# A change to a kernel

A Trainium2 kernel in raw Bass. Each change is traced through the code before it is run; then its result is given, and at the end why.

## The inputs

From the reference program:

~~~python
kernel_name = 'mk_dlrm_tower_d1_rec_r8_0af57e'
~~~

The reference program's inputs, by name, type and shape:

~~~text
r_bottom_mlp_out: float32 [2048, 128]
ids: int32 [2048, 27]
tbl_0: float32 [1000, 128]
tbl_1: float32 [12500, 128]
tbl_2: float32 [1250, 128]
tbl_3: float32 [125000, 128]
tbl_4: float32 [1000, 128]
tbl_5: float32 [12500, 128]
tbl_6: float32 [1250, 128]
tbl_7: float32 [1250, 128]
tbl_8: float32 [1000, 128]
tbl_9: float32 [12500, 128]
tbl_10: float32 [12500, 128]
tbl_11: float32 [12500, 128]
tbl_12: float32 [1000, 128]
tbl_13: float32 [1250, 128]
tbl_14: float32 [1000, 128]
tbl_15: float32 [1000, 128]
tbl_16: float32 [12500, 128]
tbl_17: float32 [12500, 128]
tbl_18: float32 [1250, 128]
tbl_19: float32 [12500, 128]
tbl_20: float32 [1250, 128]
tbl_21: float32 [1250, 128]
tbl_22: float32 [1250, 128]
tbl_23: float32 [1000, 128]
tbl_24: float32 [1250, 128]
tbl_25: float32 [1250, 128]
tbl_26: float32 [1000, 128]
W_top1: float32 [607, 512]
b_top1: float32 [512]
W_top2: float32 [512, 256]
b_top2: float32 [256]
W_top3: float32 [256, 1]
~~~

## The kernel

This version passes the check below.

~~~python
import concourse.bass as bass
from concourse import mybir
from contextlib import ExitStack
B = 2048
F = 27
D = 128
VOCAB = [1000, 12500, 1250, 125000, 1000, 12500, 1250, 1250, 1000, 12500, 12500, 12500, 1000, 1250,
         1000, 1000, 12500, 12500, 1250, 12500, 1250, 1250, 1250, 1000, 1250, 1250, 1000]
N1, N2 = 512, 256
PAIRS = F * (F - 1) // 2
ROWS = 125
SMALLEST = [f for f in range(F) if VOCAB[f] == 8 * ROWS]
NEXT = [f for f in range(F) if VOCAB[f] == 10 * ROWS]
HOT_TABLES = SMALLEST[:2] + NEXT[:1] + SMALLEST[2:]
HOT = len(HOT_TABLES)
GATHERED_TABLES = [f for f in range(F) if f not in HOT_TABLES]
GATHERED = len(GATHERED_TABLES)
ORDER = HOT_TABLES + GATHERED_TABLES
CHUNKS = [VOCAB[f] // ROWS for f in HOT_TABLES]
HALF = 128
HALVES = B // HALF
TILE = 2 * HALF
WINDOW = 4
WIDE = WINDOW * HALF
OWN = [[0, 1, 2], [3, 4], [5, 6], [7, 8]]
PARTS = 2
PIECE = 2
PIECES = [n // PIECE for n in CHUNKS]
MASKS = 8
SLOTS = 3
STAGES = 3
PAD = 32
PACK = 2
GRAM_ROWS = (PACK - 1) * PAD + F - 1
COLUMNS = 64
STRIPS = 128 // COLUMNS
STRIP = 16
SET = STRIPS * STRIP
SETS = HALF // SET
X_CHUNKS = 3
WEIGHT_LOADS = 6 + X_CHUNKS
SPLIT = 112
def spread(count, most):
    n = -(-count // most)
    sizes = [count // n + (i < count % n) for i in range(n)]
    return [(sum(sizes[:i]), size) for i, size in enumerate(sizes)]
GROUPS = spread(GATHERED, 4)
NG = len(GROUPS)
RING = 2 * NG
BLOCKS = [(F - X_CHUNKS - 3 * r, F - 1 - 3 * r) for r in range(-(-(F - 1) // X_CHUNKS))]
BLOCK_ROW = [sum(n for _, n in BLOCKS[:r]) for r in range(len(BLOCKS))]
X_ROWS = [sum(n for i, n in BLOCKS if i + c > 0) for c in range(X_CHUNKS)]
assert max(X_ROWS) <= 128
LAST = HALVES - 1
TILES = HALVES // 2
UNITS = TILES + 1
BANKS = 3
def used(n, b):
    return (n - b + BANKS - 1) // BANKS
LOOKUPS = [(k, 0, m + 1) for m in range(WINDOW) for k in OWN[m]]
FRONT = len(LOOKUPS)
AFTER = []
for h in range(LAST):
    AFTER.append([len(LOOKUPS) + i for i in range(len(OWN[h % WINDOW]))])
    LOOKUPS += [(k, h + 1, min(WINDOW, LAST - h)) for k in OWN[h % WINDOW]]
PIECES_OF = [PIECES[k] for k, _, _ in LOOKUPS]
EARLY = FRONT - NG
CASTS = [list(range(FRONT + 3, AFTER[1][1] + 1))]
for h in range(1, LAST):
    late = AFTER[h][2:] + (AFTER[h + 1][:2] if h + 1 < LAST else [])
    CASTS.append(late)
def pieces_to(n):
    return sum(PIECES_OF[:n])
def owner(piece):
    return max(n for n in range(len(LOOKUPS)) if pieces_to(n) <= piece)
FRONT_ORDER = [("lookup", n) for n in range(EARLY)]
for g in range(NG):
    FRONT_ORDER += [("transpose", 0, g), ("lookup", EARLY + g)]
FILLS = list(FRONT_ORDER)
for h in range(HALVES):
    if h > 0:
        FILLS += [("transpose", h, g) for g in range(NG)]
    if h < LAST:
        FILLS += [("lookup", n) for n in AFTER[h]]
NUMBER = {what: n for n, what in enumerate(FILLS)}
def transpose_fill(h, g):
    return NUMBER["transpose", h, g]
def lookup_fill(n):
    return NUMBER["lookup", n]
def on_scalar(fill):
    return fill < len(FRONT_ORDER) or fill % 2 == 1
def unit_columns(u):
    if u < TILES - 1:
        return u % 2, 0, TILE
    return (TILES - 1) % 2, (u - TILES + 1) * HALF, HALF
def build(nc, tables, idx_d, hot_ids_d, bottom_d, w1_d, wa_d, wb_d, b1_d, w2_d, b2_d, w3_d, ident_d, rowid_d, out_d):
    fp32, fp16, i32 = mybir.dt.float32, mybir.dt.float16, mybir.dt.int32
    f32r = mybir.dt.float32r
    ALU = mybir.AluOpType
    ACT = mybir.ActivationFunctionType
    ctx = ExitStack()
    with ctx:
        def sb(name, shape, dt):
            return ctx.enter_context(nc.sbuf_tensor(name, shape, dt))
        def ps(name, shape):
            return ctx.enter_context(nc.psum_tensor(name, shape, fp32))
        def sem(name):
            return ctx.enter_context(nc.semaphore(name))
        idx = sb("idx", [128, HALVES, GATHERED], i32)
        rows = sb("rows", [128, 2, GATHERED * D], fp32)
        eT = sb("eT", [128, HALF, PAD], fp32)
        eH = sb("eH", [128, HOT, WIDE], fp32)
        pairs = sb("pairs", [128, (F - 1) * HALF], fp32)
        x = sb("x", [128, 2, 2, X_CHUNKS * HALF], fp32)
        bottom = sb("bottom", [128, 2, TILE], fp32)
        parts = [sb(f"parts{k}", [128, PARTS, CHUNKS[k] * D], f32r) for k in range(HOT)]
        mask = sb("mask", [128, MASKS, PIECE, WIDE], f32r)
        hot_i = sb("hot_i", [128, 2, WIDE], i32)
        hot_f = sb("hot_f", [128, SLOTS, WIDE], fp16)
        rowid = sb("rowid", [128, 8 + 10], fp32)
        ident = sb("ident", [128, 128], fp32)
        w1 = sb("w1", [128, X_CHUNKS + 1, N1], fp32)
        w2 = sb("w2", [128, N1 // 128, N2], fp32)
        w3 = sb("w3", [128, N2 // 128], fp32)
        b1 = sb("b1", [128, N1 // 128], fp32)
        b2 = sb("b2", [128, N2 // 128], fp32)
        h1 = sb("h1", [128, N1 // 128, TILE], fp32)
        wb = h1[:, 0:N1 // TILE, :].rearrange("p m s -> p (m s)")
        h2 = sb("h2", [128, N2 // 128, TILE], fp32)
        y = sb("y", [1, TILE], fp32)
        col_bank = [ps(f"col_bank{b}", [128, 512]) for b in range(BANKS)]
        gram_bank = [ps(f"gram_bank{b}", [128, STRIP // PACK, 32 * PACK]) for b in range(BANKS)]
        mlp_bank = [ps(f"mlp_bank{b}", [128, 2, TILE]) for b in range(2)]
        idx_loaded = sem("idx_loaded")
        gathered = [sem(f"gathered{s}") for s in range(RING)]
        rowid_loaded = sem("rowid_loaded")
        ident_loaded = sem("ident_loaded")
        weights_loaded = sem("weights_loaded")
        w1_summed = sem("w1_summed")
        pads_cleared = sem("pads_cleared")
        table_loaded = [sem(f"table_loaded{s}") for s in range(STAGES)]
        high_made = sem("high_made")
        low_made = sem("low_made")
        hot_ids_loaded = [sem(f"hot_ids_loaded{s}") for s in range(2)]
        hot_ids_cast = sem("hot_ids_cast")
        masks_made = sem("masks_made")
        masks_used = sem("masks_used")
        col_full = [sem(f"col_full{b}") for b in range(BANKS)]
        col_copied = [sem(f"col_copied{b}") for b in range(BANKS)]
        hot_copied = sem("hot_copied")
        gram_full = [sem(f"gram_full{b}") for b in range(BANKS)]
        gram_copied = [sem(f"gram_copied{b}") for b in range(BANKS)]
        x_loaded = [sem(f"x_loaded{p}") for p in range(2)]
        bottom_loaded = [sem(f"bottom_loaded{p}") for p in range(2)]
        l1_full = sem("l1_full")
        h1_made = sem("h1_made")
        l2_full = sem("l2_full")
        h2_made = sem("h2_made")
        l3_full = sem("l3_full")
        y_made = sem("y_made")
        y_stored = sem("y_stored")
        def rows_of(h, g):
            first, size = GROUPS[g]
            return rows[:, h % 2, first * D:(first + size) * D]
        def stage_of(k):
            at = k % STAGES * 8 * D
            return pairs[:, at:at + CHUNKS[k] * D]
        def row_of(k, c):
            at = c if CHUNKS[k] == 8 else 8 + c
            return rowid[0:ROWS, at:at + 1]
        def gathered_count(h, g):
            n = h * NG + g
            return 16 * sum(GROUPS[k % NG][1] for k in range(n % RING, n + 1, RING))
        def transposed(h, g):
            n = transpose_fill(h, g)
            return eT[:, :, HOT + GROUPS[g][0]:HOT + GROUPS[g][0] + GROUPS[g][1]], \
                col_bank[n % BANKS][:, 0:GROUPS[g][1] * HALF].rearrange("p (f s) -> p s f", s=HALF)
        def looked_up(n):
            k, _, wide = LOOKUPS[n]
            first = (WINDOW - wide) * HALF if n < FRONT else 0
            return eH[:, k, first:first + wide * HALF], col_bank[lookup_fill(n) % BANKS][:, 0:wide * HALF]
        def pairs_of(s, t, j):
            a = s * SET + t * STRIP
            return pairs[0:F - 1, :].rearrange("p (g s) -> p g s", s=HALF)[:, :, a + j:a + STRIP:PACK]
        def gram_of(b, t, j):
            row = COLUMNS * t + PAD * j
            return gram_bank[b][row:row + F - 1, :, j * (F - 1):(j + 1) * (F - 1)].rearrange("p q g -> p g q")
        def x_block(h, r):
            (i, n), row = BLOCKS[r], BLOCK_ROW[r]
            c = max(0, 1 - i)
            return x[row:row + n, h // 2 % 2, h % 2, c * HALF:X_CHUNKS * HALF], \
                pairs[0:n, (i + c - 1) * HALF:(i + X_CHUNKS - 1) * HALF]
        def layer1_out(u, m):
            if u == TILES:
                return col_bank[m // 2][:, m % 2 * HALF:(m % 2 + 1) * HALF]
            _, at, size = unit_columns(u)
            return mlp_bank[m // 2][:, m % 2, at:at + size]
        def layer2_out(u, m):
            if u == TILES:
                return col_bank[2][:, m * HALF:(m + 1) * HALF]
            _, at, size = unit_columns(u)
            return mlp_bank[0][:, m, at:at + size]
        def layer3_out(u):
            if u == TILES:
                return gram_bank[0][0:1, :, :].rearrange("p q g -> p (q g)")[:, 0:HALF]
            _, _, size = unit_columns(u)
            return mlp_bank[1][0:1, 0, 0:size]
        block = ctx.enter_context(nc.Block())
        @block.gpsimd
        def _(pool):
            pool.wait_ge(idx_loaded, 16)
            for h in range(HALVES):
                for g, (first, size) in enumerate(GROUPS):
                    before = h * NG + g - RING
                    if before >= 0:
                        n = transpose_fill(before // NG, before % NG)
                        pool.wait_ge(col_full[n % BANKS], n // BANKS + 1)
                    for i in range(size):
                        f = first + i
                        pool.indirect_dma_start(
                            out=rows_of(h, g)[:, i * D:(i + 1) * D], out_offset=None, in_=tables[GATHERED_TABLES[f]],
                            in_offset=bass.IndirectOffsetOnAxis(ap=idx[:, h, f:f + 1], axis=0),
                        ).then_inc(gathered[(h * NG + g) % RING], 16)
        @block.sync
        def _(sp):
            def load_table(k):
                src = tables[HOT_TABLES[k]].rearrange("(p c) d -> p (c d)", c=CHUNKS[k])
                for a, b in ((0, SPLIT), (SPLIT, ROWS)):
                    sp.dma_start(stage_of(k)[a:b, :], src[a:b, :]).then_inc(table_loaded[k % STAGES], 16)
            def load_hot_ids(n):
                _, _, wide = LOOKUPS[n]
                if n >= 2:
                    sp.wait_ge(hot_ids_cast, n - 1)
                src = hot_ids_d[n:n + 1, 0:wide * HALF]
                sp.dma_start(hot_i[:, n % 2, 0:wide * HALF], src.broadcast_to([128, wide * HALF]))\
                    .then_inc(hot_ids_loaded[n % 2], 16)
            def load_bottom(t):
                if t >= 2:
                    sp.wait_ge(l1_full, 2 * (t - 1))
                sp.dma_start(bottom[:, t % 2, :], bottom_d[:, t * TILE:(t + 1) * TILE]).then_inc(bottom_loaded[t % 2], 16)
            def load_x(h, blocks):
                for b in range(BANKS):
                    sp.wait_ge(gram_copied[b], STRIPS * used((h + 1) * SETS, b))
                for r in blocks:
                    out, src = x_block(h, r)
                    sp.dma_start(out, src).then_inc(x_loaded[h % 2], 16)
            def store_y(t):
                sp.wait_ge(y_made, UNITS if t == TILES - 1 else t + 1)
                sp.dma_start(out_d[:, t * TILE:(t + 1) * TILE], y[:, :]).then_inc(y_stored, 16)
            sp.dma_start(idx[:, :, :].rearrange("p h f -> p (h f)"), idx_d).then_inc(idx_loaded, 16)
            load_table(0)
            load_hot_ids(0)
            sp.dma_start(rowid[:, :], rowid_d).then_inc(rowid_loaded, 16)
            load_table(1)
            load_hot_ids(1)
            load_table(2)
            sp.dma_start(ident[:, :], ident_d).then_inc(ident_loaded, 16)
            for k in range(STAGES, HOT):
                load_hot_ids(k - 1)
                sp.wait_ge(low_made, k - STAGES + 1)
                load_table(k)
            load_hot_ids(HOT - 1)
            load_hot_ids(FRONT)
            sp.dma_start(w1[:, X_CHUNKS, :], wa_d).then_inc(weights_loaded, 16)
            sp.dma_start(wb, wb_d).then_inc(weights_loaded, 16)
            for c in range(X_CHUNKS):
                sp.dma_start(w1[0:X_ROWS[c], c, :], w1_d[0:X_ROWS[c], c * N1:(c + 1) * N1]).then_inc(weights_loaded, 16)
            sp.dma_start(w2[:, :, :], w2_d.rearrange("(c p) n -> p c n", p=128)).then_inc(weights_loaded, 16)
            sp.dma_start(w3[:, :], w3_d).then_inc(weights_loaded, 16)
            sp.dma_start(b1[:, :], b1_d).then_inc(weights_loaded, 16)
            sp.dma_start(b2[:, :], b2_d).then_inc(weights_loaded, 16)
            for n in range(FRONT + 1, CASTS[0][-1] + 1):
                load_hot_ids(n)
            for h in range(HALVES):
                for n in CASTS[h] if h < LAST else ():
                    if n + 2 < len(LOOKUPS):
                        load_hot_ids(n + 2)
                if h % 2 == 0:
                    load_bottom(h // 2)
                    if h >= 4:
                        store_y(h // 2 - 2)
                if h == LAST:
                    store_y(TILES - 2)
                load_x(h, range(0, len(BLOCKS), 2) if h == LAST else range(len(BLOCKS)))
            store_y(TILES - 1)
            sp.wait_ge(y_stored, 16 * TILES)
        @block.scalar
        def _(act):
            def cast_ids(n):
                _, _, wide = LOOKUPS[n]
                act.wait_ge(hot_ids_loaded[n % 2], 16 * (n // 2) + 16)
                if n >= SLOTS:
                    act.wait_ge(masks_made, pieces_to(n - SLOTS + 1))
                nc.scalar.activation(hot_f[:, n % SLOTS, 0:wide * HALF], hot_i[:, n % 2, 0:wide * HALF], ACT.Copy)\
                    .then_inc(hot_ids_cast, 1)
            def make_high(k):
                act.wait_ge(table_loaded[k % STAGES], 32 * (k // STAGES) + 32)
                nc.scalar.activation(parts[k][0:ROWS, 0, :], stage_of(k)[0:ROWS, :], ACT.Copy).then_inc(high_made, 1)
            def copy_lookup(n):
                fill = lookup_fill(n)
                if on_scalar(fill):
                    act.wait_ge(col_full[fill % BANKS], fill // BANKS + 1)
                    out, src = looked_up(n)
                    nc.scalar.activation(out, src, ACT.Copy).then_inc(col_copied[fill % BANKS], 1)
            def copy_transposed(h, g):
                fill = transpose_fill(h, g)
                if on_scalar(fill):
                    act.wait_ge(col_full[fill % BANKS], fill // BANKS + 1)
                    out, src = transposed(h, g)
                    nc.scalar.activation(out, src, ACT.Copy).then_inc(col_copied[fill % BANKS], 1)
            def place_hot(h, m):
                at, first, last = (h - m - 1) % WINDOW * HALF, OWN[m][0], OWN[m][-1] + 1
                return nc.scalar.activation(eT[:, :, first:last].rearrange("p s f -> p f s"),
                                            eH[:, first:last, at:at + HALF], ACT.Copy)
            def place_early(h):
                for b in range(BANKS):
                    act.wait_ge(gram_full[b], used(h * SETS, b))
                for m in range(WINDOW):
                    if m != (h - 1) % WINDOW:
                        place_hot(h, m)
            def place_late(h):
                for n in AFTER[h - 1]:
                    fill = lookup_fill(n)
                    act.wait_ge(col_copied[fill % BANKS], fill // BANKS + 1)
                place_hot(h, (h - 1) % WINDOW).then_inc(hot_copied, 1)
            def copy_pairs(h):
                if h > 0:
                    act.wait_ge(x_loaded[(h - 1) % 2], 16 * len(BLOCKS) * ((h - 1) // 2 + 1))
                else:
                    act.wait_ge(low_made, HOT)
                for s in range(SETS):
                    n = h * SETS + s
                    act.wait_ge(gram_full[n % BANKS], n // BANKS + 1)
                    for j in range(PACK):
                        last = nc.scalar.activation(pairs_of(s, 1, j), gram_of(n % BANKS, 1, j), ACT.Copy)
                    last.then_inc(gram_copied[n % BANKS], 1)
            def relu1(u, b):
                _, at, size = unit_columns(u)
                act.wait_ge(l1_full, 2 * u + b + 1)
                if u == 0 and b == 0:
                    act.wait_ge(w1_summed, 1)
                for m in range(2 * b, 2 * b + 2):
                    last = nc.scalar.activation(h1[:, m, at:at + size], layer1_out(u, m), ACT.Relu, bias=b1[:, m:m + 1])
                last.then_inc(h1_made, 1)
            def relu2(u):
                _, at, size = unit_columns(u)
                act.wait_ge(l2_full, u + 1)
                for m in range(2):
                    last = nc.scalar.activation(h2[:, m, at:at + size], layer2_out(u, m), ACT.Relu, bias=b2[:, m:m + 1])
                last.then_inc(h2_made, 1)
            def copy_y(u):
                _, at, size = unit_columns(u)
                act.wait_ge(l3_full, u + 1)
                if u > 0:
                    act.wait_ge(y_stored, 16 * min(u, TILES - 1))
                nc.scalar.activation(y[0:1, at:at + size], layer3_out(u), ACT.Copy).then_inc(y_made, 1)
            for k in range(FRONT):
                make_high(k)
                cast_ids(k)
                if k - 2 >= EARLY:
                    copy_transposed(0, k - 2 - EARLY)
                if k >= 2:
                    copy_lookup(k - 2)
            cast_ids(FRONT)
            copy_transposed(0, NG - 2)
            copy_lookup(FRONT - 2)
            cast_ids(FRONT + 1)
            copy_transposed(0, NG - 1)
            copy_lookup(FRONT - 1)
            for b in range(BANKS):
                act.wait_ge(col_copied[b], used(len(FRONT_ORDER), b))
            for m in range(WINDOW):
                last = place_hot(0, m)
            last.then_inc(hot_copied, 1)
            cast_ids(FRONT + 2)
            act.wait_ge(weights_loaded, 16 * WEIGHT_LOADS)
            copy_pairs(0)
            for n in CASTS[0]:
                cast_ids(n)
            place_early(1)
            for n in AFTER[0]:
                copy_lookup(n)
            place_late(1)
            for h in range(1, HALVES):
                for n in CASTS[h] if h < LAST else ():
                    cast_ids(n)
                for g in range(NG):
                    copy_transposed(h, g)
                    if g == 2 and h % 2 == 0 and h >= 4:
                        copy_y(h // 2 - 2)
                    if h == LAST:
                        if g == 1:
                            relu1(TILES - 2, 1)
                        if g == 2:
                            relu2(TILES - 2)
                        if g == 3:
                            copy_y(TILES - 2)
                if h % 2 == 1 and 3 <= h < LAST:
                    relu1(h // 2 - 1, 1)
                if h < LAST:
                    copy_lookup(AFTER[h][0])
                copy_pairs(h)
                if h < LAST:
                    place_early(h + 1)
                    for n in AFTER[h][1:]:
                        copy_lookup(n)
                    place_late(h + 1)
                if h % 2 == 0 and h >= 2:
                    relu1(h // 2 - 1, 0)
                if h % 2 == 1 and 3 <= h < LAST:
                    relu2(h // 2 - 1)
            for b in range(BANKS):
                act.wait_ge(gram_copied[b], STRIPS * used(HALVES * SETS, b))
            for r in range(1, len(BLOCKS), 2):
                out, src = x_block(LAST, r)
                nc.scalar.dma_start(out, src).then_inc(x_loaded[LAST % 2], 16)
            for u in range(TILES - 1, UNITS):
                relu1(u, 0)
                relu1(u, 1)
            for u in range(TILES - 1, UNITS):
                relu2(u)
            for u in range(TILES - 1, UNITS):
                copy_y(u)
        @block.vector
        def _(dve):
            nc.vector.memset(eT[:, :, F:PAD], 0.0).then_inc(pads_cleared, 1)
            def make_masks(n, part=slice(None)):
                k, _, wide = LOOKUPS[n]
                dve.wait_ge(hot_ids_cast, n + 1)
                for c in range(PIECES_OF[n])[part]:
                    piece = pieces_to(n) + c
                    if piece >= MASKS:
                        old = owner(piece - MASKS)
                        at = piece - MASKS - pieces_to(old)
                        if at < PIECES_OF[old] - 1:
                            dve.wait_ge(masks_used, pieces_to(old) - old + at + 1)
                        else:
                            fill = lookup_fill(old)
                            dve.wait_ge(col_full[fill % BANKS], fill // BANKS + 1)
                    for i in range(PIECE):
                        last = nc.vector.tensor_scalar(
                            mask[0:ROWS, piece % MASKS, i, 0:wide * HALF], hot_f[0:ROWS, n % SLOTS, 0:wide * HALF],
                            row_of(k, c * PIECE + i), None, ALU.is_equal)
                    last.then_inc(masks_made, 1)
            def copy_lookup(n):
                fill = lookup_fill(n)
                if not on_scalar(fill):
                    dve.wait_ge(col_full[fill % BANKS], fill // BANKS + 1)
                    dve.wait_ge(hot_copied, LOOKUPS[n][1])
                    out, src = looked_up(n)
                    nc.vector.tensor_copy(out, src).then_inc(col_copied[fill % BANKS], 1)
            def copy_transposed(h, g):
                fill = transpose_fill(h, g)
                if not on_scalar(fill):
                    dve.wait_ge(col_full[fill % BANKS], fill // BANKS + 1)
                    out, src = transposed(h, g)
                    nc.vector.tensor_copy(out, src).then_inc(col_copied[fill % BANKS], 1)
            def copy_pairs(h):
                if h > 0:
                    dve.wait_ge(x_loaded[(h - 1) % 2], 16 * len(BLOCKS) * ((h - 1) // 2 + 1))
                for s in range(SETS):
                    n = h * SETS + s
                    dve.wait_ge(gram_full[n % BANKS], n // BANKS + 1)
                    for j in range(PACK):
                        last = nc.vector.tensor_copy(pairs_of(s, 0, j), gram_of(n % BANKS, 0, j))
                    last.then_inc(gram_copied[n % BANKS], 1)
            dve.wait_ge(rowid_loaded, 16)
            for k in range(HOT):
                dve.wait_ge(high_made, k + 1)
                nc.vector.tensor_tensor(parts[k][0:ROWS, 1, :], stage_of(k)[0:ROWS, :],
                                        parts[k][0:ROWS, 0, :].bitcast(fp32), ALU.subtract).then_inc(low_made, 1)
                make_masks(k)
            a, b, c = AFTER[0]
            make_masks(a)
            copy_pairs(0)
            make_masks(b)
            copy_lookup(a)
            make_masks(c)
            copy_lookup(b)
            dve.wait_ge(weights_loaded, 16 * WEIGHT_LOADS)
            nc.vector.tensor_tensor(w1[:, X_CHUNKS, :], w1[:, X_CHUNKS, :], wb, ALU.add).then_inc(w1_summed, 1)
            make_masks(AFTER[1][0])
            copy_lookup(c)
            make_masks(AFTER[1][1])
            for h in range(1, HALVES):
                for g in range(NG):
                    copy_transposed(h, g)
                if h == LAST:
                    copy_pairs(h)
                elif len(AFTER[h]) == 3:
                    a, b, c = AFTER[h]
                    make_masks(c, slice(0, PIECES_OF[c] - 1))
                    copy_lookup(a)
                    copy_pairs(h)
                    make_masks(c, slice(PIECES_OF[c] - 1, PIECES_OF[c]))
                    copy_lookup(b)
                    make_masks(AFTER[h + 1][0])
                    copy_lookup(c)
                    make_masks(AFTER[h + 1][1])
                else:
                    a, b = AFTER[h]
                    if h + 1 < LAST:
                        make_masks(AFTER[h + 1][0])
                    copy_lookup(a)
                    copy_pairs(h)
                    if h + 1 < LAST:
                        make_masks(AFTER[h + 1][1])
                    copy_lookup(b)
        @block.tensor
        def _(pe):
            def fill_free(fill):
                if fill >= BANKS:
                    pe.wait_ge(col_copied[fill % BANKS], fill // BANKS)
            def look_up(n):
                k, _, wide = LOOKUPS[n]
                fill = lookup_fill(n)
                fill_free(fill)
                if n < FRONT:
                    pe.wait_ge(low_made, k + 1)
                for c in range(CHUNKS[k]):
                    piece = pieces_to(n) + c // PIECE
                    if c % PIECE == 0:
                        pe.wait_ge(masks_made, piece + 1)
                    for part in range(PARTS):
                        last = nc.tensor.matmul(
                            col_bank[fill % BANKS][:, 0:wide * HALF], parts[k][0:ROWS, part, c * D:(c + 1) * D],
                            mask[0:ROWS, piece % MASKS, c % PIECE, 0:wide * HALF], start=(c == 0 and part == 0),
                            stop=(c == CHUNKS[k] - 1 and part == PARTS - 1))
                    if c == CHUNKS[k] - 1:
                        last.then_inc(col_full[fill % BANKS], 1)
                    elif c % PIECE == PIECE - 1:
                        last.then_inc(masks_used, 1)
            def transpose(h, g):
                fill = transpose_fill(h, g)
                pe.wait_ge(gathered[(h * NG + g) % RING], gathered_count(h, g))
                fill_free(fill)
                for i in range(GROUPS[g][1]):
                    last = nc.tensor.transpose(col_bank[fill % BANKS][:, i * HALF:(i + 1) * HALF],
                                               rows_of(h, g)[:, i * D:(i + 1) * D], ident[:, :])
                last.then_inc(col_full[fill % BANKS], 1)
            def multiply_pairs(h):
                for fill in (transpose_fill(h, NG - 2), transpose_fill(h, NG - 1)):
                    pe.wait_ge(col_copied[fill % BANKS], fill // BANKS + 1)
                pe.wait_ge(hot_copied, h + 1)
                for s in range(SETS):
                    n = h * SETS + s
                    if n >= BANKS:
                        pe.wait_ge(gram_copied[n % BANKS], STRIPS * (n // BANKS))
                    for q in range(STRIP // PACK):
                        for t in range(STRIPS):
                            a = s * SET + t * STRIP + q * PACK
                            last = nc.tensor.matmul(
                                gram_bank[n % BANKS][COLUMNS * t:COLUMNS * t + GRAM_ROWS, q, 0:PACK * (F - 1)],
                                eT[:, a:a + PACK, :].rearrange("p s f -> p (s f)")[:, 0:GRAM_ROWS],
                                eT[:, a:a + PACK, 1:F], start=True, stop=True)
                    last.then_inc(gram_full[n % BANKS], 1)
            def layer1(u, blocks):
                buf, at, size = unit_columns(u)
                for m in blocks:
                    if m == 0:
                        for half in ((0, 1) if u < TILES - 1 else (u - TILES + 1,)):
                            pe.wait_ge(x_loaded[half], 16 * len(BLOCKS) * (min(u, TILES - 1) + 1))
                        pe.wait_ge(bottom_loaded[buf], 16 * (min(u, TILES - 1) // 2 + 1))
                        if 0 < u < TILES:
                            pe.wait_ge(h2_made, u)
                    if m == 2 and 0 < u < TILES:
                        pe.wait_ge(y_made, u)
                    nc.tensor.matmul(layer1_out(u, m), w1[:, X_CHUNKS, m * 128:(m + 1) * 128], bottom[:, buf, at:at + size],
                                     start=True, stop=False)
                    for c in range(X_CHUNKS):
                        k = X_ROWS[c]
                        last = nc.tensor.matmul(layer1_out(u, m).rearrange("p (h s) -> p h s", s=HALF),
                                                w1[0:k, c, m * 128:(m + 1) * 128],
                                                x[0:k, buf, at // HALF:(at + size) // HALF, c * HALF:(c + 1) * HALF],
                                                start=False, stop=(c == X_CHUNKS - 1))
                    if m % 2 == 1:
                        last.then_inc(l1_full, 1)
            def layer2(u):
                _, at, size = unit_columns(u)
                pe.wait_ge(h1_made, 2 * u + 2)
                for m in range(N2 // 128):
                    for c in range(N1 // 128):
                        last = nc.tensor.matmul(layer2_out(u, m), w2[:, c, m * 128:(m + 1) * 128],
                                                h1[:, c, at:at + size], start=(c == 0), stop=(c == N1 // 128 - 1))
                last.then_inc(l2_full, 1)
            def layer3(u):
                _, at, size = unit_columns(u)
                pe.wait_ge(h2_made, u + 1)
                for c in range(N2 // 128):
                    last = nc.tensor.matmul(layer3_out(u), w3[:, c:c + 1], h2[:, c, at:at + size],
                                            start=(c == 0), stop=(c == N2 // 128 - 1))
                last.then_inc(l3_full, 1)
            for what, *which in FRONT_ORDER:
                if what == "lookup":
                    look_up(*which)
                else:
                    if which[1] == 0:
                        pe.wait_ge(ident_loaded, 16)
                    transpose(*which)
            pe.wait_ge(pads_cleared, 1)
            multiply_pairs(0)
            for n in AFTER[0]:
                look_up(n)
            for h in range(1, LAST):
                transpose(h, 0)
                transpose(h, 1)
                if h % 2 == 0 and h >= 4:
                    layer3(h // 2 - 2)
                if h % 2 == 1 and h >= 3:
                    layer1(h // 2 - 1, [3])
                for g in range(2, NG):
                    transpose(h, g)
                look_up(AFTER[h][0])
                multiply_pairs(h)
                for n in AFTER[h][1:]:
                    look_up(n)
                if h == 1:
                    pe.wait_ge(weights_loaded, 16 * WEIGHT_LOADS)
                    pe.wait_ge(w1_summed, 1)
                if h % 2 == 0 and h >= 2:
                    layer1(h // 2 - 1, range(3))
                if h % 2 == 1 and h >= 3:
                    layer2(h // 2 - 1)
            transpose(LAST, 0)
            transpose(LAST, 1)
            layer1(TILES - 2, [3])
            transpose(LAST, 2)
            layer2(TILES - 2)
            transpose(LAST, 3)
            layer3(TILES - 2)
            transpose(LAST, 4)
            multiply_pairs(LAST)
            layer1(TILES - 1, range(4))
            layer1(TILES, range(4))
            layer2(TILES - 1)
            layer2(TILES)
            layer3(TILES - 1)
            layer3(TILES)
def kernel(**inputs):
    import numpy as np
    import concourse.bacc as bacc
    from concourse.bass_utils import run_bass_kernel_spmd
    nc = bacc.Bacc("TRN2", target_bir_lowering=False, num_devices=1)
    arrays = {}
    def put(name, a):
        a = np.ascontiguousarray(a)
        arrays[name] = a
        return nc.dram_tensor(name, a.shape, mybir.dt.from_np(a.dtype), kind="ExternalInput").ap()
    ids = np.asarray(inputs["ids"])
    w_top1 = np.asarray(inputs["W_top1"])
    w1_pairs = np.zeros((max(X_ROWS), X_CHUNKS, N1), w_top1.dtype)
    for (first, n), row in zip(BLOCKS, BLOCK_ROW):
        for i in range(max(first, 1), first + X_CHUNKS):
            for j in range(i):
                a, b = max(ORDER[i], ORDER[j]), min(ORDER[i], ORDER[j])
                w1_pairs[row + j, i - first] = w_top1[D + a * (a - 1) // 2 + b]
    hot_ids = np.zeros((len(LOOKUPS), WIDE), ids.dtype)
    for n, (k, first, wide) in enumerate(LOOKUPS):
        hot_ids[n, 0:wide * HALF] = ids[first * HALF:(first + wide) * HALF, HOT_TABLES[k]]
    row_ids = [np.arange(128 * c, dtype=np.float32).reshape(128, c) for c in (8, 10)]
    tables = [put(f"in_tbl_{f}", inputs[f"tbl_{f}"]) for f in range(F)]
    args = [
        put("in_gather_ids", ids[:, GATHERED_TABLES].reshape(HALVES, HALF, GATHERED).transpose(1, 0, 2).reshape(HALF, -1)),
        put("in_hot_ids", hot_ids),
        put("in_bottom", np.asarray(inputs["r_bottom_mlp_out"]).T),
        put("in_w1_pairs", w1_pairs.reshape(-1, X_CHUNKS * N1)),
        put("in_w1_bottom_a", w_top1[0:D]),
        put("in_w1_bottom_b", w_top1[D + PAIRS:]),
        put("in_b1", np.asarray(inputs["b_top1"]).reshape(N1 // 128, 128).T),
        put("in_w2", inputs["W_top2"]),
        put("in_b2", np.asarray(inputs["b_top2"]).reshape(N2 // 128, 128).T),
        put("in_w3", np.asarray(inputs["W_top3"]).reshape(N2 // 128, 128).T),
        put("in_identity", np.eye(128, dtype=np.float32)),
        put("in_row_of_chunk", np.concatenate(row_ids, axis=1)),
    ]
    out = nc.dram_tensor("out_y", (1, B), mybir.dt.float32, kind="ExternalOutput").ap()
    build(nc, tables, *args, out)
    r = run_bass_kernel_spmd(nc, [arrays], core_ids=[0])
    return r.results[0]["out_y"].reshape(B, 1)
~~~

## The check

Each version is built for the chip and then run in the instruction-level simulator with its race detector on. The run must end, and the outputs must be finite and agree with the reference within bounds. A version can fail by a data race, a semaphore race, a deadlock, NaN or inf, wrong values, a read of memory that it has not written, or a refusal by the build. The simulator fills memory that was never written with NaN and refuses most reads of bytes that still belong to an earlier tile.

## Change 1, to the kernel above

~~~diff
--- before.py
+++ after.py
@@ -10,8 +10,7 @@
 PAIRS = F * (F - 1) // 2
 ROWS = 125
 SMALLEST = [f for f in range(F) if VOCAB[f] == 8 * ROWS]
-NEXT = [f for f in range(F) if VOCAB[f] == 10 * ROWS]
-HOT_TABLES = SMALLEST[:2] + NEXT[:1] + SMALLEST[2:]
+HOT_TABLES = SMALLEST
 HOT = len(HOT_TABLES)
 GATHERED_TABLES = [f for f in range(F) if f not in HOT_TABLES]
 GATHERED = len(GATHERED_TABLES)
@@ -22,7 +21,7 @@
 TILE = 2 * HALF
 WINDOW = 4
 WIDE = WINDOW * HALF
-OWN = [[0, 1, 2], [3, 4], [5, 6], [7, 8]]
+OWN = [[0, 1], [2, 3], [4, 5], [6, 7]]
 PARTS = 2
 PIECE = 2
 PIECES = [n // PIECE for n in CHUNKS]
@@ -117,7 +116,7 @@
         mask = sb("mask", [128, MASKS, PIECE, WIDE], f32r)
         hot_i = sb("hot_i", [128, 2, WIDE], i32)
         hot_f = sb("hot_f", [128, SLOTS, WIDE], fp16)
-        rowid = sb("rowid", [128, 8 + 10], fp32)
+        rowid = sb("rowid", [128, 8], fp32)
         ident = sb("ident", [128, 128], fp32)
         w1 = sb("w1", [128, X_CHUNKS + 1, N1], fp32)
         w2 = sb("w2", [128, N1 // 128, N2], fp32)
@@ -166,8 +165,7 @@
             at = k % STAGES * 8 * D
             return pairs[:, at:at + CHUNKS[k] * D]
         def row_of(k, c):
-            at = c if CHUNKS[k] == 8 else 8 + c
-            return rowid[0:ROWS, at:at + 1]
+            return rowid[0:ROWS, c:c + 1]
         def gathered_count(h, g):
             n = h * NG + g
             return 16 * sum(GROUPS[k % NG][1] for k in range(n % RING, n + 1, RING))
@@ -269,7 +267,7 @@
             sp.dma_start(w3[:, :], w3_d).then_inc(weights_loaded, 16)
             sp.dma_start(b1[:, :], b1_d).then_inc(weights_loaded, 16)
             sp.dma_start(b2[:, :], b2_d).then_inc(weights_loaded, 16)
-            for n in range(FRONT + 1, CASTS[0][-1] + 1):
+            for n in range(FRONT + 1, FRONT + 5):
                 load_hot_ids(n)
             for h in range(HALVES):
                 for n in CASTS[h] if h < LAST else ():
@@ -470,33 +468,21 @@
                 nc.vector.tensor_tensor(parts[k][0:ROWS, 1, :], stage_of(k)[0:ROWS, :],
                                         parts[k][0:ROWS, 0, :].bitcast(fp32), ALU.subtract).then_inc(low_made, 1)
                 make_masks(k)
-            a, b, c = AFTER[0]
+            a, b = AFTER[0]
             make_masks(a)
             copy_pairs(0)
             make_masks(b)
             copy_lookup(a)
-            make_masks(c)
-            copy_lookup(b)
             dve.wait_ge(weights_loaded, 16 * WEIGHT_LOADS)
             nc.vector.tensor_tensor(w1[:, X_CHUNKS, :], w1[:, X_CHUNKS, :], wb, ALU.add).then_inc(w1_summed, 1)
             make_masks(AFTER[1][0])
-            copy_lookup(c)
+            copy_lookup(b)
             make_masks(AFTER[1][1])
             for h in range(1, HALVES):
                 for g in range(NG):
                     copy_transposed(h, g)
                 if h == LAST:
                     copy_pairs(h)
-                elif len(AFTER[h]) == 3:
-                    a, b, c = AFTER[h]
-                    make_masks(c, slice(0, PIECES_OF[c] - 1))
-                    copy_lookup(a)
-                    copy_pairs(h)
-                    make_masks(c, slice(PIECES_OF[c] - 1, PIECES_OF[c]))
-                    copy_lookup(b)
-                    make_masks(AFTER[h + 1][0])
-                    copy_lookup(c)
-                    make_masks(AFTER[h + 1][1])
                 else:
                     a, b = AFTER[h]
                     if h + 1 < LAST:
@@ -657,7 +643,6 @@
     hot_ids = np.zeros((len(LOOKUPS), WIDE), ids.dtype)
     for n, (k, first, wide) in enumerate(LOOKUPS):
         hot_ids[n, 0:wide * HALF] = ids[first * HALF:(first + wide) * HALF, HOT_TABLES[k]]
-    row_ids = [np.arange(128 * c, dtype=np.float32).reshape(128, c) for c in (8, 10)]
     tables = [put(f"in_tbl_{f}", inputs[f"tbl_{f}"]) for f in range(F)]
     args = [
         put("in_gather_ids", ids[:, GATHERED_TABLES].reshape(HALVES, HALF, GATHERED).transpose(1, 0, 2).reshape(HALF, -1)),
@@ -671,7 +656,7 @@
         put("in_b2", np.asarray(inputs["b_top2"]).reshape(N2 // 128, 128).T),
         put("in_w3", np.asarray(inputs["W_top3"]).reshape(N2 // 128, 128).T),
         put("in_identity", np.eye(128, dtype=np.float32)),
-        put("in_row_of_chunk", np.concatenate(row_ids, axis=1)),
+        put("in_row_of_chunk", np.arange(128 * 8, dtype=np.float32).reshape(128, 8)),
     ]
     out = nc.dram_tensor("out_y", (1, B), mybir.dt.float32, kind="ExternalOutput").ap()
     build(nc, tables, *args, out)
~~~

### Trace

1. The hunks, in order.
   - Hunk 1: `HOT_TABLES = SMALLEST`. This moves HOT, GATHERED, ORDER, CHUNKS, GROUPS, and through them `eH`, `parts`, `rows` and `idx`.
   - Hunk 2: `OWN` becomes four pairs. This moves LOOKUPS, AFTER, CASTS and FILLS.
   - Hunks 3 and 4: `rowid` has 8 columns, and `row_of` indexes `c` directly.
   - Hunk 5: the SP prefetch loop becomes `range(FRONT + 1, FRONT + 5)`.
   - Hunk 6: the DVE prologue takes two lookups, and the three-lookup branch goes. `copy_lookup(b)` now follows `make_masks(AFTER[1][0])`.
   - Hunks 7 and 8: host row ids become one [128, 8] array.

2. Sizes. VOCAB is 1000 at f = 0, 4, 8, 12, 14, 15, 23, 26, so HOT = 8 and GATHERED = 19. OWN names 0..7 once each. `spread(19, 4)` gives sizes 4, 4, 4, 4, 3; NG = 5 and RING = 10 as before. The largest group needs 4*128 = 512 fp32 columns, one PSUM bank. `transposed` writes `eT` columns 8..26, and `place_hot` writes 0..7; pads stay 27..31. All 27 are covered. `rows` grows 1024 bytes and `idx` 64, while `parts` loses 10240 and `eH` 2048, so SBUF shrinks.

3. Row numbers. Each hot table has 8 chunks. `load_table` views it as "(p c) d" with c=8, so row p*8+c is at partition p. The new host array holds p*8+c at [p, c], and `row_of` reads column c up to 7. `rowid` is [128, 8] and its DMA source is [128, 8]. Ids up to 999 are exact in fp16. Stages of 1024 columns at 0, 1024, 2048 fit in the 3328 columns of `pairs`. Values agree, and `w1_pairs` is built from the new ORDER.

4. Fill numbers. FRONT = 8, EARLY = 3. FRONT_ORDER is L0 L1 L2 T0 L3 T1 L4 T2 L5 T3 L6 T4 L7, thirteen fills, 0..12. Then L8 = 13, L9 = 14; h=1 has T at 15..19, L10 = 20, L11 = 21; each later half adds 7. Half h has its lookups at 13+7h and 14+7h. LAST has T at 113..117. LOOKUPS has 8 + 30 = 38 entries.
   `on_scalar` is true below 13, then for odd fills, so 13 goes to ACT and 14 to DVE. Successive fills of one bank differ by 3 and alternate engines after 13. Can two engines' increments of one `col_copied[b]` cross? `fill_free` holds fill n until n-3 is copied, so they are chained.

5. Front loop on ACT. For k = 5, 6, 7 `copy_transposed(0, k - 5)` precedes `copy_lookup(k-2)`: fills 3,4; 5,6; 7,8. The tail copies T3 (9), L6 (10), T4 (11), L7 (12). The order matches PE. `used(13, b)` is 5, 4, 4, which sums to 13. `cast_ids(8)` waits for masks of lookups 0..5; mask 5 needs L3 done (fill 4, needing fill 1 copied), already satisfied. `cast_ids(9)` needs masks of 6, thus L4. `cast_ids(10)` needs masks of 7, thus L5. None waits on something behind it.

6. Is each id load issued once, in order? Before the weights SP loads 0..8. The new loop gives 9, 10, 11, 12. CASTS[0] = range(11, 12) = [11], so h=0 loads 13. CASTS[1] = [12, 13] loads 14, 15; CASTS[12] = [34, 35] loads 36, 37; CASTS[13] loads nothing by `n + 2 < len(LOOKUPS)`; CASTS[14] is empty. The old bound `CASTS[0][-1] + 1` = 12 would have skipped load 12; the new bound includes it.
   ACT casts 8, 9, 10, then 11, then 12, 13 and so on: each once, in order.

7. Could load 12 stall SP? It waits `hot_ids_cast` >= 11, casts 0..10. Cast 10 comes before ACT's weights wait, and the weights were issued ahead of load 9, so neither waits on the other. Load 13 waits for cast 11, which ACT makes after `copy_pairs(0)`. That needs nothing later from SP. `load_x(0)` follows. At h=1 loads 14 and 15 wait for casts 12 and 13, which ACT makes at the top of h=1. Load n+2 on one parity semaphore waits for cast n, which waited for load n, so its increments do not mix.

8. Mask ring. Every lookup has 4 pieces, and MASKS = 8 is two lookups. Mask n reuses lookup n-2's slots, with three `masks_used` counts each (3*old + at + 1), and the last piece waits `col_full`. `hot_f` slot n%3 waits for masks through n-3.
   DVE prologue: mask 8; pairs 0; mask 9; `copy_lookup(8)` (fill 13, a no-op on DVE); w1 sum; mask 10 (needs L8 done); copy L9 (fill 14); mask 11 (needs L9 done, cast 11). ACT's `place_late(1)` waits for fill 14's copy. By then casts 9 and 10 are made, so DVE reaches it. Cast 11 needs mask 8 only.

9. Does moving `copy_lookup(b)` behind mask 10 stop PE? L9 (fill 14) needs fill 11 copied, which happened. T2 of h=1 is fill 17 and needs 14 copied; mask 10 does not depend on it. No cycle.

10. Middle trip, h=4: L at 41 and 42. ACT casts 18 and 19 at the top, needing masks 15 and 16, both made in DVE's h=3. DVE then makes mask 18, needing lookup 16 (`AFTER[4][0]`, issued before `multiply_pairs(4)`; its bank needs T2 copied, already due). After pairs it makes mask 19, needing lookup 17, then copies fill 42. ACT copies fill 41 before its pairs. PE's next T2 needs 42. All resolve. Every AFTER row has two entries, so `a, b = AFTER[h]` unpacks for h=14 too, where the guards skip masks.

11. Is `eH` overwritten while read? DVE copies wait `hot_copied` >= h+1, after `place_hot` of half h. ACT's `place_early(h+1)` excludes `m = h % 4`, the group being refilled, and `place_late` waits both copies. At h=0 tables 0 and 1 are refilled, and `place_early(1)` reads m = 1, 2, 3. Disjoint.

12. LAST. `multiply_pairs(15)` waits fills 116 and 117 only. Is T2 = 115 covered? It is odd, copied by ACT, and 117 is copied later by ACT. T0 = 113 and T1 = 114 are covered by `fill_free` of 116 and 117. The Trainium skill says ScalarE is strict FIFO, so the wait on 117 also covers 115. Hence `eT` is complete and `col_bank[1]` (115 % 3 = 1) is free before `layer1(TILES)`. ACT's order T0 copy, relu1, T2 copy, relu2, `copy_y`, T4 copy follows PE's T0, T1, layer1, T2, layer2, T3, layer3, T4, without a cycle.

13. Gather ring: `before // NG` is h-2 with the same group and size, so `gathered_count` sums equal sizes. Pool waits on the renumbered `col_full`, which matches step 4.

14. Nothing above stays open. The riskiest access is the T2 copy in the last half, which has no wait of its own; the same-engine copy of fill 117, awaited in `multiply_pairs`, closes it. The riskiest constant is the prefetch bound, and `FRONT + 5` closes that. The forecast is that the version passes.

Verdict before the run: it passes the check (chance of passing: 91 in 100).

### Result

The version passed the check. It also gave the right result on a Trainium2 chip.

## Why change 1 passed

A near version deadlocked:

~~~text
DeadlockException: Deadlock detected!
simulate(): machine quiescent with 14 timeline(s) still parked — deadlock:
  Core 0: ACT waits for SP, SP waits for ACT.
  Core 0: ACT is stuck at I-1471 (EventSemaphore, just before kernel.py:292): hot_ids_loaded0 (Sem121) is 96 and must be >= 112. SP I-1108 (DMACopy, kernel.py:233) would add 16, but SP is stuck at it; 11 more instructions would add to it.
  Core 0: SP is stuck at I-1108 (DMACopy, kernel.py:233): hot_ids_cast (Sem123) is 12 and must be >= 13. ACT I-1472 (Activation, kernel.py:292) would add 1, but comes 1 instruction after I-1471, where ACT is stuck; 25 more instructions would add to it.
[cut]
~~~

From that version to this one:

~~~diff
--- before.py
+++ after.py
@@ -268,5 +268,5 @@
             sp.dma_start(b1[:, :], b1_d).then_inc(weights_loaded, 16)
             sp.dma_start(b2[:, :], b2_d).then_inc(weights_loaded, 16)
-            for n in range(FRONT + 1, CASTS[0][-1] + 1):
+            for n in range(FRONT + 1, FRONT + 5):
                 load_hot_ids(n)
             for h in range(HALVES):
~~~

The change could most easily break at the handover from SP's prefetch to its per-half loads. With eight hot tables, FRONT is 8 and `CASTS[0]` is only [11]. The half loop's first load is therefore 11 + 2 = 13. The prefetch must issue 9 to 12, and `range(FRONT + 1, FRONT + 5)` does exactly that.

The near version kept `CASTS[0][-1] + 1` = 12 and so issued 9, 10 and 11. Load 12 never existed. The even ids semaphore then held loads 0, 2, 4, 6, 8 and 10, six times 16, which is the message's 96. `cast_ids(12)` needs 16 * 6 + 16 = 112. SP had gone on to load 14, whose `sp.wait_ge(hot_ids_cast, n - 1)` needs 13, while only casts 0 to 11 were done, which is the message's 12. Each waited for the other.

The old bound was right in the nine-table kernel. There FRONT is 9 and `CASTS[0]` is [12, 13], so the prefetch ended at 13 and the half loop began at 14. The rule comes from the code: the prefetch must end one below `CASTS[0][0] + 2`. The message confirms it.

The trace in hindsight. The forecast was right. Step 6 decided it: it recounted the loads and saw that the old bound "would have skipped load 12". Step 7 added that load 12 cannot stall SP. Step 10 is false in one place: "needing masks 15 and 16, both made in DVE's h=3". `AFTER[3]` is [14, 15], so mask 15 is made in DVE's h=2; h=3 makes masks 16 and 17. The mask is earlier than stated, so the conclusion stands. No step rested on left-out lines or a guess. The pass settles the order of the prologue copies in steps 8 and 9 for the simulator, and the stated chip result agrees.

To carry over. When a change to table counts shortens a schedule list, recount where a prefetch loop ends and where the steady loop's `n + 2` begins, so that each load is issued once.
